# A change to a kernel

A Trainium2 kernel in raw Bass. Each change is traced through the code before it is run; then its result is given, and at the end why.

## The inputs

The reference program's inputs, by name, type and shape:

~~~text
dense_ctx: float32 [512, 16]
ids: int32 [512, 26]
tbl_0: float32 [12500, 32]
tbl_1: float32 [12500, 32]
tbl_2: float32 [1000, 32]
tbl_3: float32 [125000, 32]
tbl_4: float32 [12500, 32]
tbl_5: float32 [125000, 32]
tbl_6: float32 [1000, 32]
tbl_7: float32 [1000, 32]
tbl_8: float32 [12500, 32]
tbl_9: float32 [1000, 32]
tbl_10: float32 [1250, 32]
tbl_11: float32 [12500, 32]
tbl_12: float32 [125000, 32]
tbl_13: float32 [125000, 32]
tbl_14: float32 [1250, 32]
tbl_15: float32 [125000, 32]
tbl_16: float32 [1000, 32]
tbl_17: float32 [12500, 32]
tbl_18: float32 [1250, 32]
tbl_19: float32 [125000, 32]
tbl_20: float32 [12500, 32]
tbl_21: float32 [1250, 32]
tbl_22: float32 [125000, 32]
tbl_23: float32 [1250, 32]
tbl_24: float32 [1250, 32]
tbl_25: float32 [1250, 32]
W_top1: float32 [272, 512]
b_top1: float32 [512]
W_top2: float32 [512, 256]
b_top2: float32 [256]
W_top3: float32 [256, 1]
L0_rec_W1: float32 [128, 26, 26]
L0_rec_b1: float32 [128]
L0_rec_W2: float32 [128, 128, 26]
L0_rec_b2: float32 [128]
~~~

## The kernel

This version passes the check below.

~~~python
from contextlib import ExitStack
import numpy as np
import concourse.bass as bass
from concourse import mybir
F32 = mybir.dt.float32
I32 = mybir.dt.int32
ALU = mybir.AluOpType
ACT = mybir.ActivationFunctionType
P = 128
EMB = 32
FIELDS = 26
NB, NA = 8, 10
A0 = 2 * NB
SHIFTS = NA // 2
WRAP = SHIFTS - 1
PB = [sum(2 * (NB - e) for e in range(d)) for d in range(NB + 1)]
PA = PB[NB]
PHALF = PA + SHIFTS * NA
PONE = PHALF + NA // 2
PBC = PONE + 1
PAIRS = PBC + NB * NB
assert PONE == P - 1 and A0 + NA == FIELDS
ONE = FIELDS
JW = FIELDS + 1
J1 = NA + 1
H = 128
BATCH = 512
TILES = BATCH // P
QUADS = 4
GROUPS = P // QUADS
GSTEP = 8
STEPS = GROUPS // GSTEP
GBANK = 4
NBANK = GBANK * QUADS
NSTEP = GSTEP * QUADS
GPROD = 4
PRODS = GROUPS // GPROD
COL_B = PAIRS
COL_A = COL_B + A0
PCOLS = COL_A + NA + WRAP
M1 = PAIRS - P + A0
X_A = PAIRS
X_CB = X_A + A0 * NA
X_AB = X_CB + NB * NB
X_AC = X_AB + NA * NB
X_BC = X_AC + NA * NB
WCOLS = X_BC + NB * NB
CROSS_A = A0 * NA
CROSS_B = NB * NB + 2 * NA * NB
GRAM = NA // 2
GSLOTS = 3
BANDS = [(64, 0, 3, 0), (96, 3, 3, 0), (0, 6, 2, 1), (32, 8, 2, 1)]
K1 = 96 + A0
ORDER = [2, 6, 7, 9, 16, 10, 14, 0, 1, 3, 4, 5, 8, 11, 12, 13, 18, 23, 15, 17, 19, 20, 21, 22, 24, 25]
PARTS = [(0, A0, COL_B), (A0, 23, COL_A), (23, FIELDS, COL_A + 23 - A0)]
PACE = [0, 0, 0, 0, 0, 1, 1, 2, 3, 4, 5, 6, 7, 8, 9, 9, 10, 12, 13, 14]
WINDOW = 3
SMALL = [0, 1, 2, 3, 4, 5, 6, 16, 17]
CHUNKS = [8, 8, 8, 8, 8, 10, 10, 10, 10]
MAXC = max(CHUNKS)
SPLACE = [EMB * sum(CHUNKS[:e]) for e in range(len(SMALL) + 1)]
PICKS = [(0, 2), (2, 4), (4, 5), (5, 6), (6, 7), (7, 8), (8, 9)]
SHALF = 5
CROWS = P
CBITS = 7
PICKED = [7, 3, 3, 3]
FIRST = [sum(PICKED[:t]) for t in range(TILES + 1)]
NEEDS = [[sum(SMALL[e0] < PARTS[part][1] for e0, _ in PICKS[:n]) for part in range(3)] for n in PICKED]
def looked(t):
    return PICKS[PICKED[t] - 1][1]
def gathered(t, part):
    return [f for f in range(*PARTS[part][0:2]) if f not in SMALL[:looked(t)]]
GATHERS = [(t, part, f) for t in range(TILES) for part in range(3) for f in gathered(t, part)]
def in_ring(k):
    return sum(t > 0 and i % WINDOW == k % WINDOW for i, (t, _, _) in enumerate(GATHERS[:k]))
LOOKED = {1: [(), (), (0, 1), (2,)], 2: [(), (0,), (1,), (2,)]}
WARM = 22
D_CTX = 16
N_TOP1 = 512
N_TOP2 = 256
MT1 = N_TOP1 // P
MT2 = N_TOP2 // P
RING = [3, 4, 5, 0, 1, 2]
W2PARTS = [(0, 8), (8, 16), (16, 26)]
SETUP = [("fold", j, 4) for j in range(0, A0, 4)] + [("fold", j, 2) for j in range(A0, FIELDS, 2)]
SETUP += [("ctB", x, 2) for x in range(0, A0, 2)]
SETUP += [("ctA", x, min(3, NA - x)) for x in range(0, NA, 3)]
SETUP += [("v0", j, min(4, FIELDS - j)) for j in range(A0, FIELDS, 4)]
SETUP += [("v1", x, min(4, NA - x)) for x in range(0, NA, 4)]
SETUP += [("v0", j, 4) for j in range(0, A0, 4)]
DONE = {kind: q + 1 for q, (kind, first, n) in enumerate(SETUP)}
FOLDS = DONE["fold"]
CROSSES = DONE["ctA"]
HIGH = CROSSES + 3
J2 = list(range(A0, FIELDS)) + list(range(A0))
HOME = [RING[q % len(RING)] for q in range(CROSSES)] + [0, 1, 2] + [3, 4, 0] + [3, 4, 0, 2]
FREE = [max([p + 1 for p in range(q) if HOME[p] == HOME[q]], default=0) for q in range(len(SETUP))]
BEHIND = {1: 0, 2: 1, 3: 2, 4: 3, 5: 4, 6: 5, 7: 6}
def dlrm_tower(nc, io, tables, out):
    with ExitStack() as ctx:
        def sb(name, shape, dt=F32):
            return ctx.enter_context(nc.sbuf_tensor(name, shape, dt))
        def sem(name):
            return ctx.enter_context(nc.semaphore(name))
        w1p = sb("w1p", [P, 2, WCOLS])
        w1t = sb("w1t", [P, 2, 1 + GSLOTS, H])
        w2t = sb("w2t", [P, FIELDS, H])
        wt1 = sb("wt1", [P, 2, N_TOP1])
        wt1c = sb("wt1c", [D_CTX, N_TOP1])
        wt2 = sb("wt2", [P, MT1, N_TOP2])
        vec = sb("vec", [P, 9])
        dctx = sb("dctx", [D_CTX, BATCH])
        ident = sb("ident", [P, P])
        quad = sb("quad", [P, QUADS])
        b2x32 = sb("b2x32", [P, 1])
        w1s = sb("w1s", [P, WCOLS])
        z1w = sb("z1w", [P, 1 + GSLOTS, H])
        ct_a = sb("ct_a", [P, NA, CROSS_A])
        ct_b = sb("ct_b", [P, A0, CROSS_B])
        fold_b = sb("fold_b", [P, A0, P])
        fold_a = sb("fold_a", [P, NA, PAIRS])
        v0 = sb("v0", [P, FIELDS, H])
        v1 = sb("v1", [P, GRAM, H])
        idx = sb("idx", [P, TILES, FIELDS], I32)
        idb = sb("idb", [P, 2, len(SMALL) * P], I32)
        onehot = idb[:].bitcast(F32)
        place_of = sb("place_of", [P, 1], I32)
        placef_of = sb("placef_of", [P, 1])
        chunk_no = sb("chunk_no", [P, MAXC], I32)
        chunkf = sb("chunkf", [P, MAXC])
        small = sb("small", [P, SPLACE[-1]])
        part_of = sb("part_of", [P, TILES, FIELDS], I32)
        partf = sb("partf", [P, TILES, FIELDS])
        chosen = sb("chosen", [P, TILES, len(SMALL), MAXC])
        picked = w1p[:, 0, 0:512]
        rows = [sb(f"rows{t}", [P, FIELDS, EMB]) for t in range(TILES)]
        prod = sb("prod", [P, GROUPS, PCOLS])
        diag = sb("diag", [P, GROUPS, QUADS, JW])
        t0 = sb("t0", [P, JW, P])
        t1 = sb("t1", [P, GRAM + GSLOTS, P])
        z = [sb(f"z{i}", [P, P]) for i in range(2)]
        h1 = sb("h1", [P, MT1, P])
        ones = h1[:, 0, :]
        h2 = sb("h2", [P, MT2, P])
        y = sb("y", [1, BATCH])
        bank = [ctx.enter_context(nc.psum_tensor(f"bank{i}", [P, 512], F32)) for i in range(8)]
        Z1, Z2 = bank[2], bank[1]
        L1 = [bank[3], bank[4], bank[5], bank[0]]
        L2, L3 = bank[1:3], bank[5]
        factors = [bank[6][:].rearrange("p (g f) -> p g f", f=A0),
                   bank[7][:, 0:GROUPS * NA].rearrange("p (g f) -> p g f", f=NA)]
        def slot_of(j):
            return (j + NB) % A0
        def home(q):
            return bank[HOME[q]]
        def arrive(pick):
            return bank[7 - pick % 2]
        s_idx = sem("s_idx")
        s_got0 = [sem(f"s_got0_{part}") for part in range(3)]
        s_got = [sem(f"s_got{i}") for i in range(WINDOW)]
        s_w1p, s_w1t, s_vec, s_wt = (sem(n) for n in ("s_w1p", "s_w1t", "s_vec", "s_wt"))
        s_idb = [sem(f"s_idb{t}") for t in range(TILES)]
        s_small = [sem(f"s_small{i}") for i in range(2)]
        s_w2 = [sem(f"s_w2{i}") for i in range(len(W2PARTS))]
        s_iota = sem("s_iota")
        s_oh = sem("s_oh")
        s_ch = sem("s_ch")
        s_em = sem("s_em")
        s_pick = sem("s_pick")
        s_sum = sem("s_sum")
        s_diag = sem("s_diag")
        s_late = sem("s_late")
        s_ident = sem("s_ident")
        s_w1s = sem("s_w1s")
        s_z1w = sem("s_z1w")
        s_pad = sem("s_pad")
        s_dv = sem("s_dv")
        s_cross = sem("s_cross")
        s_su = sem("s_su")
        s_sf = sem("s_sf")
        s_turn = [sem(f"s_turn{i}") for i in range(3)]
        s_dup = sem("s_dup")
        s_fac = [sem(f"s_fac{i}") for i in range(3)]
        s_pa = sem("s_pa")
        s_pb = sem("s_pb")
        s_m0 = sem("s_m0")
        s_m1 = sem("s_m1")
        s_e0 = sem("s_e0")
        s_e1 = sem("s_e1")
        s_eg = sem("s_eg")
        s_z1 = sem("s_z1")
        s_z2 = sem("s_z2")
        s_z1s = sem("s_z1s")
        s_z2s = sem("s_z2s")
        s_l1 = sem("s_l1")
        s_h1 = sem("s_h1")
        s_l2 = sem("s_l2")
        s_h2 = sem("s_h2")
        s_l3 = sem("s_l3")
        s_y = sem("s_y")
        s_out = sem("s_out")
        def bands(s):
            m1 = bank[3 * (s % 2) + 2]
            n = slice(s * NSTEP, (s + 1) * NSTEP)
            return [(t1[p0:p0 + A0, GRAM + slot:GRAM + slot + nb, n],
                     m1[64:64 + A0, 0:NSTEP * J1].rearrange("p (n j) -> p j n", n=NSTEP)[:, b:b + nb])
                    for p0, b, nb, slot in BANDS]
        block = ctx.enter_context(nc.Block())
        @block.sync
        def _(sp):
            sp.dma_start(idx[:], io["ids"]).then_inc(s_idx, 16)
            sp.dma_start(idb[:, 0, :], on_all(io["idt"], 0)).then_inc(s_idb[0], 16)
            sp.dma_start(small[:, 0:SPLACE[SHALF]], io["small"][:, 0:SPLACE[SHALF]]).then_inc(s_small[0], 16)
            sp.dma_start(small[:, SPLACE[SHALF]:], io["small"][:, SPLACE[SHALF]:]).then_inc(s_small[1], 16)
            (j0, j1), got = W2PARTS[-1], s_w2[-1]
            sp.dma_start(w2t[:, j0:j1, :], io["w2t"][:, j0:j1, :]).then_inc(got, 16)
            sp.dma_start(idb[:, 1, 0:looked(1) * P], on_all(io["idt"], 1)).then_inc(s_idb[1], 16)
            sp.wait_ge(s_m0, 1)
            sp.dma_start(w1t[:], io["w1t"]).then_inc(s_w1t, 16)
            sp.wait_ge(s_m0, 2)
            sp.dma_start(wt1[:], io["W_top1"][0:2 * H, :].rearrange("(c p) n -> p c n", p=P)).then_inc(s_wt, 16)
            sp.dma_start(wt1c[:], io["W_top1"][2 * H:2 * H + D_CTX, :]).then_inc(s_wt, 16)
            sp.wait_ge(s_m0, 3)
            sp.dma_start(wt2[:], io["W_top2"].rearrange("(c p) n -> p c n", p=P)).then_inc(s_wt, 16)
            for t in range(2, TILES):
                sp.wait_ge(s_em, FIRST[t - 1])
                sp.dma_start(idb[:, t % 2, 0:looked(t) * P], on_all(io["idt"], t)).then_inc(s_idb[t], 16)
            sp.wait_ge(s_y, TILES)
            sp.dma_start(out.rearrange("(o b) c -> o (b c)", o=1), y[:]).then_inc(s_out, 16)
            sp.wait_ge(s_out, 16)
        @block.gpsimd
        def _(pool):
            nc.gpsimd.memset(ones, 1.0).then_inc(s_ident, 1)
            pool.wait_ge(s_ident, 1)
            nc.gpsimd.affine_select(out=ident[:], in_=ones, compare_op=ALU.is_equal, fill=0.0, base=0,
                                    pattern=[[-1, P]], channel_multiplier=1).then_inc(s_ident, 1)
            nc.gpsimd.iota(place_of[:], pattern=[[0, 1]], base=0, channel_multiplier=1).then_inc(s_iota, 1)
            nc.gpsimd.iota(chunk_no[:], pattern=[[1, MAXC]], base=0, channel_multiplier=0).then_inc(s_iota, 1)
            pool.wait_ge(s_idx, 16)
            for k, (t, part, f) in enumerate(GATHERS):
                if k < len(PACE):
                    if PACE[k]:
                        pool.wait_ge(s_sf, PACE[k])
                else:
                    pool.wait_ge(s_got[k % WINDOW], 16 * in_ring(k))
                pool.indirect_dma_start(
                    rows[t][:, f, :], None, tables[f],
                    bass.IndirectOffsetOnAxis(ap=idx[:, t, f:f + 1], axis=0)).then_inc(
                        s_got[k % WINDOW] if t else s_got0[part], 16)
        @block.tensor
        def _(pe):
            pe.wait_ge(s_ident, 2)
            for _ in range(WARM):
                nc.tensor.matmul(bank[7][:, 0:P], ident[:], ident[:], start=True, stop=True)
            def look_up(t, pick):
                e0, e1 = PICKS[pick]
                ps = arrive(pick)
                if pick == 0:
                    pe.wait_ge(s_oh, t + 1)
                if t == 0 and e0 in (0, SHALF):
                    pe.wait_ge(s_small[e0 // SHALF], 16)
                if t and pick == 0:
                    pe.wait_ge(s_pb, t * PRODS)
                if t or pick >= 2:
                    pe.wait_ge(s_pick, FIRST[t] + pick - 1)
                for e in range(e0, e1):
                    c = slice(SPLACE[e] - SPLACE[e0], SPLACE[e + 1] - SPLACE[e0])
                    mm = nc.tensor.matmul(ps[:, c], onehot[:, t % 2, e * P:(e + 1) * P],
                                          small[:, SPLACE[e]:SPLACE[e + 1]], start=True, stop=True)
                mm.then_inc(s_em, 1)
            def make(q):
                kind, x0, n = SETUP[q]
                ps = home(q)
                if FREE[q]:
                    pe.wait_ge(s_sf, FREE[q])
                if kind == "fold":
                    if x0 == 0:
                        pe.wait_ge(s_w1s, 1)
                    for i, (j0, j1) in enumerate(W2PARTS):
                        if x0 == j0:
                            pe.wait_ge(s_w2[i], 16)
                    width = P if x0 < A0 else PAIRS
                    for i in range(n):
                        mm = nc.tensor.matmul(ps[:, i * width:(i + 1) * width], w2t[:, x0 + i, :], w1s[:, 0:width],
                                              start=True, stop=True)
                elif kind == "ctB":
                    c0 = X_CB if x0 < NB else X_AB
                    for i in range(n):
                        mm = nc.tensor.matmul(ps[:, i * CROSS_B:(i + 1) * CROSS_B], w2t[:, x0 + i, :],
                                              w1s[:, c0:c0 + CROSS_B], start=True, stop=True)
                elif kind == "ctA":
                    for i in range(n):
                        mm = nc.tensor.matmul(ps[:, i * CROSS_A:(i + 1) * CROSS_A], w2t[:, A0 + x0 + i, :],
                                              w1s[:, X_A:X_A + CROSS_A], start=True, stop=True)
                elif kind == "v0":
                    if x0 in (0, A0):
                        pe.wait_ge(s_cross, 1 if x0 else 2)
                    for i in range(n):
                        j = x0 + i
                        weights = fold_a[:, j - A0, 0:P] if j >= A0 else fold_b[:, slot_of(j), :]
                        mm = nc.tensor.transpose(ps[:, i * H:(i + 1) * H], weights, ident[:])
                elif kind == "v1":
                    for i in range(n):
                        mm = nc.tensor.transpose(ps[0:64, i * H:(i + 1) * H], fold_a[:, x0 + i, P:PAIRS], ident[:])
                mm.then_inc(s_su, 1)
            def step(t, s):
                b0 = 3 * (s % 2)
                if s == 0:
                    pe.wait_ge(s_pa, 2 * t + 1)
                    if t == 0:
                        pe.wait_ge(s_late, 1)
                        pe.wait_ge(s_sf, CROSSES - 4)
                    pe.wait_ge(s_diag, (t + 1) * len(PARTS) - 1)
                if s == STEPS // 2:
                    pe.wait_ge(s_pa, 2 * t + 2)
                if t == 0 and s == 1:
                    pe.wait_ge(s_sf, CROSSES)
                if s >= 2:
                    pe.wait_ge(s_e0, t * STEPS + s - 1)
                for g in range(GSTEP):
                    G = s * GSTEP + g
                    if G % GPROD == 0:
                        pe.wait_ge(s_pb, t * PRODS + G // GPROD + 1)
                    if t and s == 0 and g == GBANK:
                        pe.wait_ge(s_h2, t * MT2)
                    m0 = bank[b0 + g // GBANK][:].rearrange("p (g r j) -> p g r j", g=GBANK, r=QUADS)
                    mm = nc.tensor.matmul(m0[:, g % GBANK, :, 0:JW], prod[:, G, 0:P], diag[:, G, :, :], start=True, stop=True)
                mm.then_inc(s_m0, 1)
                if t == 0 and s == 0:
                    pe.wait_ge(s_sf, CROSSES - 3)
                if t and s == 1:
                    pe.wait_ge(s_y, t)
                if s >= 2:
                    pe.wait_ge(s_e1, t * STEPS + s - 1)
                    pe.wait_ge(s_eg, t * STEPS + s - 1)
                for g in range(GSTEP):
                    G = s * GSTEP + g
                    m1 = bank[b0 + 2][0:M1, 0:NSTEP * J1].rearrange("p (g r j) -> p g r j", g=GSTEP, r=QUADS)
                    mm = nc.tensor.matmul(m1[:, g], prod[:, G, P:P + M1], diag[:, G, :, A0:], start=True, stop=True)
                mm.then_inc(s_m1, 1)
            def z2(j0, j1, end=False):
                for j in range(j0, j1):
                    mm = nc.tensor.matmul(Z2[:, 0:P], v0[:, J2[j], :], t0[:, J2[j], :], start=j == 0,
                                          stop=end and j == j1 - 1)
                if end:
                    mm.then_inc(s_z2, 1)
            def z2_low(t, end):
                pe.wait_ge(s_e1, (t + 1) * STEPS)
                for x in range(GRAM):
                    mm = nc.tensor.matmul(Z2[:, 0:P], v1[:, x, :], t1[:, x, :], start=False, stop=end and x == GRAM - 1)
                if end:
                    mm.then_inc(s_z2, 1)
            def z1():
                nc.tensor.matmul(Z1[:, 0:P], z1w[:, 0, :], t0[:, ONE, :], start=True, stop=False)
                for x in range(GSLOTS):
                    mm = nc.tensor.matmul(Z1[:, 0:P], z1w[0:K1, 1 + x, :], t1[0:K1, GRAM + x, :], start=False,
                                          stop=x == GSLOTS - 1)
                mm.then_inc(s_z1, 1)
            def chunk(m):
                return slice(m * P, (m + 1) * P)
            def layer1(t):
                for m in range(MT1):
                    if m == MT1 - 1:
                        pe.wait_ge(s_z2s, t + 1)
                    nc.tensor.matmul(L1[m][:, 0:P], wt1c[:, chunk(m)], dctx[:, t * P:(t + 1) * P], start=True, stop=False)
                for m in range(MT1):
                    nc.tensor.matmul(L1[m][:, 0:P], wt1[:, 1, chunk(m)], z[1][:], start=False, stop=False)
                pe.wait_ge(s_z1s, t + 1)
                for m in range(MT1):
                    mm = nc.tensor.matmul(L1[m][:, 0:P], wt1[:, 0, chunk(m)], z[0][:], start=False, stop=True)
                    mm.then_inc(s_l1, 1)
            def layer2(t):
                for c in range(MT1):
                    pe.wait_ge(s_h1, t * MT1 + c + 1)
                    for m in range(MT2):
                        mm = nc.tensor.matmul(L2[m][:, 0:P], wt2[:, c, chunk(m)], h1[:, c, :], start=c == 0,
                                              stop=c == MT1 - 1)
                        if c == MT1 - 1:
                            mm.then_inc(s_l2, 1)
            def layer3(t):
                for c in range(MT2):
                    pe.wait_ge(s_h2, t * MT2 + c + 1)
                    mm = nc.tensor.matmul(L3[0:1, 0:P], vec[:, 7 + c:8 + c], h2[:, c, :], start=c == 0, stop=c == MT2 - 1)
                mm.then_inc(s_l3, 1)
            for q in range(CROSSES):
                make(q)
                if q in BEHIND:
                    look_up(0, BEHIND[q])
            for s in range(STEPS):
                step(0, s)
            look_up(1, 0)
            look_up(1, 1)
            pe.wait_ge(s_e0, STEPS - 1)
            pe.wait_ge(s_e1, STEPS - 1)
            pe.wait_ge(s_eg, STEPS - 1)
            for q in range(CROSSES, HIGH):
                make(q)
            pe.wait_ge(s_e0, STEPS)
            for q in range(HIGH, DONE["v1"]):
                make(q)
            pe.wait_ge(s_sf, HIGH)
            z2(0, NA)
            look_up(1, 2)
            for q in range(DONE["v1"], len(SETUP)):
                make(q)
            pe.wait_ge(s_sf, DONE["v1"])
            z2_low(0, False)
            pe.wait_ge(s_sf, len(SETUP))
            z2(NA, FIELDS, True)
            pe.wait_ge(s_eg, STEPS)
            pe.wait_ge(s_pad, 1)
            pe.wait_ge(s_z1w, 1)
            pe.wait_ge(s_vec, 32)
            pe.wait_ge(s_wt, 48)
            z1()
            layer1(0)
            layer2(0)
            for t in range(1, TILES):
                more = t < TILES - 1
                for s in range(STEPS):
                    step(t, s)
                    if s == 0:
                        layer3(t - 1)
                    if more:
                        for pick in LOOKED[t][s]:
                            look_up(t + 1, pick)
                pe.wait_ge(s_e0, (t + 1) * STEPS)
                z2(0, FIELDS)
                z2_low(t, True)
                pe.wait_ge(s_eg, (t + 1) * STEPS)
                z1()
                layer1(t)
                layer2(t)
            layer3(TILES - 1)
        @block.scalar
        def _(act):
            act.dma_start(w1p[:], io["w1p"]).then_inc(s_w1p, 16)
            for i, (j0, j1) in enumerate(W2PARTS[:-1]):
                act.dma_start(w2t[:, j0:j1, :], io["w2t"][:, j0:j1, :]).then_inc(s_w2[i], 16)
            act.dma_start(vec[:], io["vec"]).then_inc(s_vec, 16)
            act.dma_start(dctx[:], io["dctx"]).then_inc(s_vec, 16)
            def take(q):
                kind, x0, n = SETUP[q]
                ps = home(q)
                act.wait_ge(s_su, q + 1)
                if kind == "fold" and x0 < A0:
                    ins = nc.scalar.copy(fold_b[:, slot_of(x0):slot_of(x0) + n, :].rearrange("p j q -> p (j q)"),
                                         ps[:, 0:n * P])
                elif kind == "fold":
                    ins = nc.scalar.copy(fold_a[:, x0 - A0:x0 - A0 + n, :].rearrange("p j q -> p (j q)"),
                                         ps[:, 0:n * PAIRS])
                elif kind == "ctB":
                    ins = nc.scalar.copy(ct_b[:, x0:x0 + n, :].rearrange("p x c -> p (x c)"), ps[:, 0:n * CROSS_B])
                elif kind == "ctA":
                    ins = nc.scalar.copy(ct_a[:, x0:x0 + n, :].rearrange("p x c -> p (x c)"), ps[:, 0:n * CROSS_A])
                elif kind == "v0":
                    ins = nc.scalar.copy(v0[:, x0:x0 + n, :], ps[:, 0:n * H].rearrange("p (j h) -> p j h", h=H))
                elif kind == "v1":
                    src = ps[0:64, 0:n * H].rearrange("p (j h) -> p j h", h=H)
                    slot = x0 // 2
                    nc.scalar.copy(v1[0:64, slot:slot + n // 2, :], src[:, 0:n:2, :])
                    ins = nc.scalar.copy(v1[64:P, slot:slot + n // 2, :], src[:, 1:n:2, :])
                ins.then_inc(s_sf, 1)
            def evict(t):
                for s in range(STEPS):
                    b0 = 3 * (s % 2)
                    act.wait_ge(s_m0, t * STEPS + s + 1)
                    if s == 0 and t:
                        act.wait_ge(s_z1, t)
                    n0 = s * NSTEP
                    for b in range(GSTEP // GBANK):
                        src = bank[b0 + b][:].rearrange("p (n j) -> p j n", n=NBANK)[:, 0:JW]
                        n = n0 + b * NBANK
                        ins = nc.scalar.copy(t0[:, :, n:n + NBANK], src)
                    ins.then_inc(s_e0, 1)
                    if s == 0 and t:
                        copy_y(t - 1)
                    act.wait_ge(s_m1, t * STEPS + s + 1)
                    def low(p0, slots, js):
                        src = bank[b0 + 2][0:64, 0:NSTEP * J1].rearrange("p (n j) -> p j n", n=NSTEP)[:, js]
                        dst = t1[p0:p0 + 64, slots, n0:n0 + NSTEP]
                        return nc.scalar.copy(dst, src)
                    low(0, slice(0, GRAM), slice(0, NA, 2))
                    low(64, slice(0, GRAM), slice(1, NA, 2))
                    low(0, slice(GRAM, GRAM + 1), slice(NA, J1)).then_inc(s_e1, 1)
                    if t == 0 and s < STEPS - 1:
                        put_bands(s)
            def put_bands(s):
                for dst, src in bands(s):
                    ins = nc.scalar.copy(dst, src)
                ins.then_inc(s_eg, 1)
            def spread(t, part):
                f0, f1, col = PARTS[part]
                act.wait_ge(s_turn[part], t + 1)
                for r in range(QUADS):
                    ins = nc.scalar.activation(diag[:, :, r, f0:f1], prod[:, :, col:col + f1 - f0], ACT.Identity,
                                               scale=quad[:, r:r + 1])
                ins.then_inc(s_diag, 1)
            def take_factor(t, part):
                f0, f1, col = PARTS[part]
                act.wait_ge(s_turn[part], t + 1)
                act.wait_ge(s_pick, FIRST[t + 1] - (part == 0))
                nc.scalar.copy(factors[part][:, :, 0:f1 - f0], prod[:, :, col:col + f1 - f0]).then_inc(s_fac[part], 1)
                if part == 1:
                    nc.scalar.copy(prod[:, :, COL_A + NA:COL_A + NA + WRAP],
                                   prod[:, :, COL_A:COL_A + WRAP]).then_inc(s_dup, 1)
            def relu1(t):
                for m in range(MT1):
                    act.wait_ge(s_l1, t * MT1 + m + 1)
                    nc.scalar.activation(h1[:, m, :], L1[m][:, 0:P], ACT.Relu, bias=vec[:, 1 + m:2 + m]).then_inc(s_h1, 1)
            def relu2(t):
                for m in range(MT2):
                    act.wait_ge(s_l2, t * MT2 + m + 1)
                    nc.scalar.activation(h2[:, m, :], L2[m][:, 0:P], ACT.Relu, bias=vec[:, 5 + m:6 + m]).then_inc(s_h2, 1)
            def copy_y(t):
                act.wait_ge(s_l3, t + 1)
                nc.scalar.copy(y[0:1, t * P:(t + 1) * P].rearrange("p (r g) -> p r g", r=QUADS),
                               L3[0:1, 0:P].rearrange("p (g r) -> p r g", r=QUADS)).then_inc(s_y, 1)
            for q in range(FOLDS + 1):
                take(q)
            spread(0, 0)
            for q in range(FOLDS + 1, CROSSES - 6):
                take(q)
            spread(0, 1)
            for q in range(CROSSES - 6, CROSSES):
                take(q)
            evict(0)
            for q in range(CROSSES, HIGH):
                take(q)
            put_bands(STEPS - 1)
            for q in range(HIGH, len(SETUP)):
                take(q)
            act.wait_ge(s_vec, 32)
            for t in range(TILES):
                more = t < TILES - 1
                if t:
                    evict(t)
                if more and t == 0:
                    take_factor(t + 1, 0)
                if more:
                    spread(t + 1, 0)
                if more and t:
                    take_factor(t + 1, 0)
                if more:
                    take_factor(t + 1, 1)
                if more and t:
                    spread(t + 1, 1)
                act.wait_ge(s_z2, t + 1)
                nc.scalar.activation(z[1][:], Z2[:, 0:P], ACT.Identity, bias=b2x32[:, 0:1]).then_inc(s_z2s, 1)
                act.wait_ge(s_z1, t + 1)
                nc.scalar.copy(z[0][:], Z1[:, 0:P]).then_inc(s_z1s, 1)
                if more and t == 0:
                    spread(t + 1, 1)
                relu1(t)
                if more:
                    spread(t + 1, 2)
                relu2(t)
            copy_y(TILES - 1)
        @block.vector
        def _(dve):
            chain = [0]
            def link(ins):
                chain[0] += 1
                ins.then_inc(s_dv, 1)
            def linked():
                dve.wait_ge(s_dv, chain[0])
            link(nc.vector.memset(prod[:, :, PONE], 1.0))
            link(nc.vector.memset(quad[:], 0.0))
            link(nc.vector.memset(diag[:, :, :, PARTS[2][0]:JW], 0.0))
            linked()
            for r in range(QUADS):
                nc.vector.memset(quad[32 * r:32 * r + 32, r:r + 1], 1.0)
                link(nc.vector.memset(diag[32 * r:32 * r + 32, :, r, ONE], 1.0))
            def one_hot(t):
                dve.wait_ge(s_idb[t], 16)
                n = looked(t) * P
                link(nc.vector.tensor_scalar(idb[:, t % 2, 0:n], idb[:, t % 2, 0:n], CROWS - 1, None, ALU.bitwise_and))
                linked()
                nc.vector.tensor_scalar(onehot[:, t % 2, 0:n], idb[:, t % 2, 0:n], placef_of[:, 0:1], None,
                                        ALU.is_equal).then_inc(s_oh, 1)
            link(nc.vector.memset(t1[:, GRAM:GRAM + GSLOTS, :], 0.0))
            dve.wait_ge(s_iota, 2)
            link(nc.vector.tensor_copy(placef_of[:], place_of[:]))
            link(nc.vector.tensor_copy(chunkf[:], chunk_no[:]))
            linked()
            dve.wait_ge(s_idx, 16)
            link(nc.vector.tensor_scalar(part_of[:], idx[:], CBITS, None, ALU.logical_shift_right))
            linked()
            link(nc.vector.tensor_copy(partf[:], part_of[:]))
            dve.wait_ge(s_w1p, 16)
            nc.vector.tensor_tensor(w1s[:], w1p[:, 0, :], w1p[:, 1, :], ALU.add).then_inc(s_w1s, 1)
            linked()
            for e0, e1 in ((0, SMALL.index(A0)), (SMALL.index(A0), len(SMALL))):
                f0, n = SMALL[e0], e1 - e0
                ins = nc.vector.tensor_tensor(chosen[:, :, e0:e1, :],
                                              with_dims(partf[:, 0, f0:f0 + 1], (FIELDS, TILES), (1, n), (0, MAXC)),
                                              with_dims(chunkf[:], (0, TILES), (0, n), (1, MAXC)), ALU.is_equal)
            ins.then_inc(s_ch, 1)
            one_hot(0)
            def pick(t, i):
                e0, e1 = PICKS[i]
                n, cs = e1 - e0, CHUNKS[e0]
                width = n * EMB * cs
                if t == 0 and i == 0:
                    dve.wait_ge(s_ch, 1)
                dve.wait_ge(s_em, FIRST[t] + i + 1)
                if t or i:
                    dve.wait_ge(s_sum, FIRST[t] + i)
                nc.vector.tensor_tensor(
                    picked[:, 0:width].rearrange("p (f k c) -> p f k c", f=n, c=cs),
                    arrive(i)[:, 0:width].rearrange("p (f k c) -> p f k c", f=n, c=cs),
                    with_dims(chosen[:, t, e0, 0:1], (MAXC, n), (0, EMB), (1, cs)), ALU.mult).then_inc(s_pick, 1)
                dve.wait_ge(s_pick, FIRST[t] + i + 1)
                nc.vector.tensor_reduce(rows[t][:, SMALL[e0]:SMALL[e0] + n, :],
                                        picked[:, 0:width].rearrange("p (f k c) -> p f k c", f=n, c=cs),
                                        mybir.AxisListType.X, ALU.add).then_inc(s_sum, 1)
            def turn(t, part):
                f0, f1, col = PARTS[part]
                if t == 0:
                    dve.wait_ge(s_got0[part], 16 * len(gathered(0, part)))
                else:
                    end = 1 + max(k for k, (tile, p, _) in enumerate(GATHERS) if (tile, p) == (t, part))
                    for k in range(end, end + WINDOW):
                        dve.wait_ge(s_got[k % WINDOW], 16 * in_ring(k))
                dve.wait_ge(s_sum, FIRST[t] + NEEDS[t][part])
                if t and part == 0:
                    dve.wait_ge(s_m1, t * STEPS)
                nc.vector.transpose(prod[:, :, col:col + f1 - f0].rearrange("p g f -> p f g"),
                                    rows[t][:, f0:f1, :]).then_inc(s_turn[part], 1)
            def first_factors(part):
                f0, f1, col = PARTS[part]
                dve.wait_ge(s_turn[part], 1)
                nc.vector.tensor_copy(factors[part][:, :, 0:f1 - f0], prod[:, :, col:col + f1 - f0]).then_inc(s_fac[part], 1)
                if part == 1:
                    nc.vector.tensor_copy(prod[:, :, COL_A + NA:COL_A + NA + WRAP],
                                          prod[:, :, COL_A:COL_A + WRAP]).then_inc(s_dup, 1)
            def lows(t, half):
                dve.wait_ge(s_fac[0], t + 1)
                n = GROUPS // 2
                products_low(nc.vector, prod, factors[0], half * n, n).then_inc(s_pa, 1)
            def lasts(t, half):
                dve.wait_ge(s_fac[2], t + 1)
                for s in range(half * PRODS // 2, (half + 1) * PRODS // 2):
                    products_last(nc.vector, prod, factors[1], s * GPROD, GPROD).then_inc(s_pb, 1)
            def products(t):
                f0, f1, col = PARTS[2]
                if t:
                    lows(t, 0)
                turn(t, 2)
                dve.wait_ge(s_fac[1], t + 1)
                dve.wait_ge(s_dup, t + 1)
                dve.wait_ge(s_turn[2], t + 1)
                nc.vector.tensor_copy(factors[1][:, :, f0 - A0:f1 - A0], prod[:, :, col:col + f1 - f0]).then_inc(s_fac[2], 1)
                if t == 0:
                    for r in range(QUADS):
                        q = slice(32 * r, 32 * r + 32)
                        ins = nc.vector.tensor_copy(diag[q, :, r, f0:f1], prod[q, :, col:col + f1 - f0])
                    ins.then_inc(s_late, 1)
                lasts(t, 0)
                lows(t, 1)
                lasts(t, 1)
            def take_bands(t, s):
                if t and s == 0:
                    dve.wait_ge(s_z1, t)
                dve.wait_ge(s_m1, t * STEPS + s + 1)
                for dst, src in bands(s):
                    ins = nc.vector.tensor_copy(dst, src)
                ins.then_inc(s_eg, 1)
            def add(terms, second, last):
                if second:
                    linked()
                for dest, *term in terms:
                    if term[second] is not None:
                        ins = nc.vector.tensor_tensor(dest, dest, term[second], ALU.add)
                if last:
                    ins.then_inc(s_cross, 1)
                else:
                    link(ins)
            linked()
            for i in range(PICKED[0]):
                pick(0, i)
            dve.wait_ge(s_vec, 32)
            nc.vector.tensor_scalar(b2x32[:], vec[:, 0:1], float(EMB), None, ALU.mult).then_inc(s_pad, 1)
            turn(0, 0)
            first_factors(0)
            lows(0, 0)
            turn(0, 1)
            first_factors(1)
            products(0)
            one_hot(1)
            dve.wait_ge(s_sf, DONE["ctB"])
            terms = last_terms(fold_a, ct_b)
            add(terms, 0, False)
            add(terms, 1, True)
            dve.wait_ge(s_sf, DONE["ctA"])
            terms = low_terms(fold_b, ct_a, ct_b)
            add(terms, 0, False)
            add(terms, 1, True)
            for i in range(PICKED[1]):
                pick(1, i)
            dve.wait_ge(s_w1t, 16)
            nc.vector.tensor_tensor(z1w[:], w1t[:, 0, :, :], w1t[:, 1, :, :], ALU.add).then_inc(s_z1w, 1)
            turn(1, 0)
            turn(1, 1)
            products(1)
            for t in range(1, TILES - 1):
                take_bands(t, 0)
                one_hot(t + 1)
                for s in range(1, STEPS):
                    take_bands(t, s)
                    for i in LOOKED[t][s]:
                        pick(t + 1, i)
                turn(t + 1, 0)
                turn(t + 1, 1)
                products(t + 1)
            for s in range(STEPS):
                take_bands(TILES - 1, s)
def on_all(ids, t):
    return bass.AP(tensor=ids.tensor, offset=ids.offset + t * len(SMALL) * P, ap=[[0, P], [1, looked(t) * P]])
def with_dims(ap, *dims):
    return bass.AP(tensor=ap.tensor, offset=ap.offset, ap=[list(ap.ap[0])] + [list(d) for d in dims])
def last_terms(fold_a, ct_b):
    terms = []
    side = NB * CROSS_B + X_AC - X_AB - (X_AB - X_CB)
    for d in range(NB):
        n = NB - d
        ab = X_AB - X_CB
        terms.append((with_dims(fold_a[:, 0, PB[d]:], (n, 2), (PAIRS, NA), (1, n)),
                      with_dims(ct_b[:, d, ab:], (side, 2), (NB, NA), (CROSS_B + 1, n)),
                      with_dims(ct_b[:, 0, ab + d:], (side, 2), (NB, NA), (CROSS_B + 1, n)) if d else None))
    terms.append((with_dims(fold_a[:, 0, PBC:], (PAIRS, NA), (NB, NB), (1, NB)),
                  with_dims(ct_b[:, 0, X_AC - X_CB:], (NB, NA), (CROSS_B, NB), (1, NB)),
                  with_dims(ct_b[:, NB, 0:], (NB, NA), (1, NB), (CROSS_B, NB))))
    return terms
def low_terms(fold_b, ct_a, ct_b):
    terms = []
    side = NB * CROSS_B + X_BC - X_AB
    for d in range(NB):
        n = NB - d
        terms.append((with_dims(fold_b[:, 0, PB[d]:], (NB * P + n, 2), (P, NB), (1, n)),
                      with_dims(ct_b[:, d, 0:], (side, 2), (NB, NB), (CROSS_B + 1, n)),
                      with_dims(ct_b[:, 0, d:], (side, 2), (NB, NB), (CROSS_B + 1, n)) if d else None))
    for d in range(SHIFTS + 1):
        col = PA + d * NA
        for i, n, up in ((0, NA - d, d), (NA - d, d, d - NA)):
            if d == SHIFTS:
                n = n if i == 0 else 0
            if n:
                terms.append((with_dims(fold_b[:, 0, col + i:], (P, A0), (1, n)),
                              with_dims(ct_a[:, i + up, i:], (NA, A0), (CROSS_A + 1, n)),
                              with_dims(ct_a[:, i, i + up:], (NA, A0), (CROSS_A + 1, n)) if d else None))
    return terms
def products_low(eng, prod, factor, g0, groups):
    g = slice(g0, g0 + groups)
    for d in range(NB):
        n = NB - d
        eng.tensor_tensor(prod[:, g, PB[d]:PB[d + 1]].rearrange("p g (c i) -> p g c i", c=2),
                          with_dims(factor[:, g, 0:], (A0, groups), (NB, 2), (1, n)),
                          with_dims(prod[:, g0, COL_B + d:], (PCOLS, groups), (NB, 2), (1, n)), ALU.mult)
    return eng.tensor_tensor(prod[:, g, PBC:PAIRS].rearrange("p g (b c) -> p g b c", c=NB),
                             with_dims(factor[:, g, 0:], (A0, groups), (1, NB), (0, NB)),
                             with_dims(prod[:, g0, COL_B + NB:], (PCOLS, groups), (0, NB), (1, NB)), ALU.mult)
def products_last(eng, prod, factor, g0, groups):
    g = slice(g0, g0 + groups)
    eng.tensor_tensor(prod[:, g, PA:PHALF].rearrange("p g (d i) -> p g d i", i=NA),
                      with_dims(factor[:, g, :], (NA, groups), (0, SHIFTS), (1, NA)),
                      with_dims(prod[:, g, COL_A:], (PCOLS, groups), (1, SHIFTS), (1, NA)), ALU.mult)
    return eng.tensor_tensor(prod[:, g, PHALF:PONE], factor[:, g, 0:NA // 2],
                             prod[:, g, COL_A + SHIFTS:COL_A + 2 * SHIFTS], ALU.mult)
def pair_columns():
    cols = [None] * WCOLS
    for d in range(NB):
        for c in range(2):
            for i in range(NB - d):
                cols[PB[d] + c * (NB - d) + i] = (c * NB + i, c * NB + i + d)
    for d in range(SHIFTS):
        for i in range(NA):
            cols[PA + d * NA + i] = (A0 + i, A0 + (i + d) % NA)
    for i in range(NA // 2):
        cols[PHALF + i] = (A0 + i, A0 + i + SHIFTS)
    first, second, last = range(NB), range(NB, A0), range(A0, FIELDS)
    blocks = [(PBC, first, second), (X_A, list(second) + list(first), last), (X_CB, second, first),
              (X_AB, last, first), (X_AC, last, second), (X_BC, first, second)]
    for at, outer, inner in blocks:
        for k, (i, l) in enumerate((i, l) for i in outer for l in inner):
            cols[at + k] = (i, l)
    return cols
def layouts(inputs):
    f = {n: np.asarray(inputs[n]) for n in inputs if not n.startswith("tbl_")}
    W1, W2 = f["L0_rec_W1"][:, ORDER][:, :, ORDER], f["L0_rec_W2"][:, :, ORDER]
    ids = f["ids"][:, ORDER]
    small = np.zeros((CROWS, SPLACE[-1]), np.float32)
    for e, j in enumerate(SMALL):
        table = np.zeros((CHUNKS[e] * CROWS, EMB), np.float32)
        rows = np.asarray(inputs[f"tbl_{ORDER[j]}"])
        table[0:len(rows)] = rows
        small[:, SPLACE[e]:SPLACE[e + 1]] = table.reshape(CHUNKS[e], CROWS, EMB).transpose(1, 2, 0).reshape(CROWS, -1)
    cols = pair_columns()
    w1p = np.zeros((P, 2, WCOLS), np.float32)
    for c, pair in enumerate(cols):
        if pair is None:
            w1p[:, 0, c] = f["L0_rec_b1"]
            continue
        i, l = pair
        w1p[:, 0, c] = W1[:, i, l]
        if i != l:
            w1p[:, 1, c] = W1[:, l, i]
    w1t = np.zeros((P, 2, 1 + GSLOTS, H), np.float32)
    w1t[:, :, 0, :] = w1p[:, :, 0:P].transpose(2, 1, 0)
    w1t[0:64, :, 1, :] = w1p[:, :, P:PAIRS].transpose(2, 1, 0)
    for p0, b, nb, slot in BANDS:
        for k in range(nb):
            w1t[p0:p0 + A0, 0, 1 + slot + k, :] = W1[:, 0:A0, A0 + b + k].T
            w1t[p0:p0 + A0, 1, 1 + slot + k, :] = W1[:, A0 + b + k, 0:A0].T
    vec = np.concatenate([f["L0_rec_b2"].reshape(1, P), f["b_top1"].reshape(MT1, P), f["b_top2"].reshape(MT2, P),
                          f["W_top3"].reshape(MT2, P)]).T
    return {
        "ids": ids.reshape(TILES, P, FIELDS).transpose(1, 0, 2),
        "idt": ids[:, SMALL].reshape(TILES, P, len(SMALL)).transpose(0, 2, 1).reshape(1, -1),
        "small": small,
        "w1p": w1p,
        "w1t": w1t,
        "w2t": W2.transpose(1, 2, 0),
        "vec": vec,
        "dctx": f["dense_ctx"].reshape(TILES, QUADS, GROUPS, D_CTX).transpose(3, 0, 2, 1).reshape(D_CTX, BATCH),
        "W_top1": f["W_top1"],
        "W_top2": f["W_top2"],
    }
def kernel(**inputs):
    import concourse.bacc as _bacc
    from concourse.bass_utils import run_bass_kernel_spmd as _run
    nc = _bacc.Bacc("TRN2", target_bir_lowering=False, num_devices=1)
    laid = layouts(inputs)
    laid.update({f"tbl_{i}": np.asarray(inputs[f"tbl_{ORDER[i]}"]) for i in sorted({f for _, _, f in GATHERS})})
    arrays, aps = {}, {}
    for name, a in laid.items():
        a = np.ascontiguousarray(a)
        arrays[f"in_{name}_dram"] = a
        aps[name] = nc.dram_tensor(f"in_{name}_dram", a.shape, mybir.dt.from_np(a.dtype), kind="ExternalInput").ap()
    out = nc.dram_tensor("out_0_dram", (BATCH, 1), F32, kind="ExternalOutput").ap()
    dlrm_tower(nc, aps, [aps.get(f"tbl_{i}") for i in range(FIELDS)], out)
    r = _run(nc, [arrays], core_ids=[0])
    return r.results[0]["out_0_dram"]
~~~

## The check

Each version is built for the chip and then run in the instruction-level simulator with its race detector on. The run must end, and the outputs must be finite and agree with the reference within bounds. A version can fail by a data race, a semaphore race, a deadlock, NaN or inf, wrong values, a read of memory that it has not written, or a refusal by the build. The simulator fills memory that was never written with NaN and refuses most reads of bytes that still belong to an earlier tile.

## Change 1, to the kernel above

~~~diff
--- before.py
+++ after.py
@@ -63,14 +63,15 @@
 SHALF = 5
 CROWS = P
 CBITS = 7
-PICKED = [7, 3, 3, 3]
+PICKED = [7, 5, 3, 3]
 FIRST = [sum(PICKED[:t]) for t in range(TILES + 1)]
-NEEDS = [[sum(SMALL[e0] < PARTS[part][1] for e0, _ in PICKS[:n]) for part in range(3)] for n in PICKED]
+NEEDS = [[max((i + 1 for i in range(n) if SMALL[PICKS[i][0]] in range(*PARTS[part][0:2])), default=0)
+          for part in range(3)] for n in PICKED]
 def looked(t):
     return PICKS[PICKED[t] - 1][1]
 def gathered(t, part):
     return [f for f in range(*PARTS[part][0:2]) if f not in SMALL[:looked(t)]]
-GATHERS = [(t, part, f) for t in range(TILES) for part in range(3) for f in gathered(t, part)]
+GATHERS = [(t, part, f) for t in range(TILES) for part in ((1, 0, 2) if t else (0, 1, 2)) for f in gathered(t, part)]
 def in_ring(k):
     return sum(t > 0 and i % WINDOW == k % WINDOW for i, (t, _, _) in enumerate(GATHERS[:k]))
 LOOKED = {1: [(), (), (0, 1), (2,)], 2: [(), (0,), (1,), (2,)]}
@@ -388,8 +389,6 @@
                     look_up(0, BEHIND[q])
             for s in range(STEPS):
                 step(0, s)
-            look_up(1, 0)
-            look_up(1, 1)
             pe.wait_ge(s_e0, STEPS - 1)
             pe.wait_ge(s_e1, STEPS - 1)
             pe.wait_ge(s_eg, STEPS - 1)
@@ -400,13 +399,20 @@
                 make(q)
             pe.wait_ge(s_sf, HIGH)
             z2(0, NA)
-            look_up(1, 2)
+            look_up(1, 0)
+            look_up(1, 1)
+            pe.wait_ge(s_sf, DONE["v1"])
+            z2_low(0, False)
             for q in range(DONE["v1"], len(SETUP)):
                 make(q)
-            pe.wait_ge(s_sf, DONE["v1"])
-            z2_low(0, False)
-            pe.wait_ge(s_sf, len(SETUP))
-            z2(NA, FIELDS, True)
+            look_up(1, 2)
+            look_up(1, 3)
+            for q in range(DONE["v1"], len(SETUP)):
+                pe.wait_ge(s_sf, q + 1)
+                j0 = NA + SETUP[q][1]
+                z2(j0, j0 + 4, q == len(SETUP) - 1)
+                if q == DONE["v1"] + 1:
+                    look_up(1, 4)
             pe.wait_ge(s_eg, STEPS)
             pe.wait_ge(s_pad, 1)
             pe.wait_ge(s_z1w, 1)
@@ -489,13 +495,14 @@
                 for dst, src in bands(s):
                     ins = nc.scalar.copy(dst, src)
                 ins.then_inc(s_eg, 1)
-            def spread(t, part):
+            def spread(t, part, r0=0, r1=QUADS):
                 f0, f1, col = PARTS[part]
                 act.wait_ge(s_turn[part], t + 1)
-                for r in range(QUADS):
+                for r in range(r0, r1):
                     ins = nc.scalar.activation(diag[:, :, r, f0:f1], prod[:, :, col:col + f1 - f0], ACT.Identity,
                                                scale=quad[:, r:r + 1])
-                ins.then_inc(s_diag, 1)
+                if r1 == QUADS:
+                    ins.then_inc(s_diag, 1)
             def take_factor(t, part):
                 f0, f1, col = PARTS[part]
                 act.wait_ge(s_turn[part], t + 1)
@@ -528,29 +535,28 @@
             for q in range(CROSSES, HIGH):
                 take(q)
             put_bands(STEPS - 1)
-            for q in range(HIGH, len(SETUP)):
+            for q in range(HIGH, DONE["v1"]):
+                take(q)
+            spread(1, 1)
+            for q in range(DONE["v1"], len(SETUP)):
                 take(q)
             act.wait_ge(s_vec, 32)
             for t in range(TILES):
                 more = t < TILES - 1
                 if t:
                     evict(t)
-                if more and t == 0:
-                    take_factor(t + 1, 0)
-                if more:
-                    spread(t + 1, 0)
                 if more and t:
-                    take_factor(t + 1, 0)
+                    spread(t + 1, 1)
                 if more:
                     take_factor(t + 1, 1)
-                if more and t:
-                    spread(t + 1, 1)
+                    take_factor(t + 1, 0)
+                    spread(t + 1, 0, 0, QUADS // 2)
                 act.wait_ge(s_z2, t + 1)
                 nc.scalar.activation(z[1][:], Z2[:, 0:P], ACT.Identity, bias=b2x32[:, 0:1]).then_inc(s_z2s, 1)
                 act.wait_ge(s_z1, t + 1)
                 nc.scalar.copy(z[0][:], Z1[:, 0:P]).then_inc(s_z1s, 1)
-                if more and t == 0:
-                    spread(t + 1, 1)
+                if more:
+                    spread(t + 1, 0, QUADS // 2, QUADS)
                 relu1(t)
                 if more:
                     spread(t + 1, 2)
@@ -622,7 +628,8 @@
                     end = 1 + max(k for k, (tile, p, _) in enumerate(GATHERS) if (tile, p) == (t, part))
                     for k in range(end, end + WINDOW):
                         dve.wait_ge(s_got[k % WINDOW], 16 * in_ring(k))
-                dve.wait_ge(s_sum, FIRST[t] + NEEDS[t][part])
+                if NEEDS[t][part]:
+                    dve.wait_ge(s_sum, FIRST[t] + NEEDS[t][part])
                 if t and part == 0:
                     dve.wait_ge(s_m1, t * STEPS)
                 nc.vector.transpose(prod[:, :, col:col + f1 - f0].rearrange("p g f -> p f g"),
@@ -692,26 +699,27 @@
             terms = last_terms(fold_a, ct_b)
             add(terms, 0, False)
             add(terms, 1, True)
+            turn(1, 1)
             dve.wait_ge(s_sf, DONE["ctA"])
             terms = low_terms(fold_b, ct_a, ct_b)
             add(terms, 0, False)
             add(terms, 1, True)
             for i in range(PICKED[1]):
                 pick(1, i)
+            turn(1, 0)
             dve.wait_ge(s_w1t, 16)
             nc.vector.tensor_tensor(z1w[:], w1t[:, 0, :, :], w1t[:, 1, :, :], ALU.add).then_inc(s_z1w, 1)
-            turn(1, 0)
-            turn(1, 1)
             products(1)
             for t in range(1, TILES - 1):
                 take_bands(t, 0)
                 one_hot(t + 1)
                 for s in range(1, STEPS):
                     take_bands(t, s)
+                    if s == 1:
+                        turn(t + 1, 1)
                     for i in LOOKED[t][s]:
                         pick(t + 1, i)
                 turn(t + 1, 0)
-                turn(t + 1, 1)
                 products(t + 1)
             for s in range(STEPS):
                 take_bands(TILES - 1, s)
~~~

### Trace

1. Hunks in order.
 - `PICKED[1]` goes from 3 to 5. `NEEDS` becomes the last pick inside a part's own range. `GATHERS` for t>0 goes part 1, 0, 2. These touch s_em, s_pick, s_sum, s_got, idb and rows[1].
 - PE tile 0: look_up(1,0..1) moves behind z2(0,NA). z2_low(0) moves ahead of the last makes. look_up(1,2), (1,3) and (1,4) surround a split z2 in bank1.
 - `spread` gains r0/r1, and s_diag rises only when r1 is 4.
 - ACT: spread(1,1) goes between take(v1) and take(v0 low). Later order is spread 1, factor 1, factor 0, half of spread 0, then the other half after the z copies.
 - DVE `turn`: the s_sum wait is skipped when the need is 0. turn(1,1) goes between the two cross adds, turn(1,0) before z1w, and turn(t+1,1) behind take_bands(t,1).

2. Constants. PA=72, PONE=127, PBC=128, PAIRS=192, COL_B=192, COL_A=208, PCOLS=222, M1=80. FIRST=[0,7,12,15,18]. SETUP: folds 0..8, ctB 9..16, ctA 17..20, high v0 21..23, v1 24..26, low v0 27..30. So CROSSES=21, HIGH=24, DONE["v1"]=27, length 31.

3. NEEDS. Tile 0 gives [5,7,0], tile 1 [5,0,0], tiles 2 and 3 [3,0,0]. Does part 1 of tile 1 hold looked-up fields? looked(1)=7 covers fields 0..6 only. Fields 16 and 17 are then in gathered(1,1), so part 1 comes wholly from DMA. Part 2 never has a small field. The skipped waits guard nothing.

4. Gathers. Tile 0 has 17 (9+5+3). Tile 1 has part 1 at k=17..23, part 0 (fields 7..15) at 24..32, part 2 at 33..35. Tile 2 begins at 36. k=17,18,19 are paced by s_sf 12,13,14 and are the first on s_got[2],[0],[1]. k=20 waits s_got[2]>=16. From there each gather waits for every earlier one on its semaphore, so partial counts of two DMAs never mix. turn(1,1) has end=24: it waits 32 on s_got[0] (18,21), 32 on s_got[1] (19,22) and 48 on s_got[2] (17,20,23). All seven are covered exactly.

5. Lookup banks. Tile 1 picks 0..4 use banks 7,6,7,6,7. Pick 0 waits s_pb>=8, so tile 0's factors in both banks have been read. Pick 2 waits s_pick>=8, pick 3 >=9, pick 4 >=10: each is the multiply of the pick two back. take_factor(1,1) writes bank7 after s_pick>=12 (pick 4 read). take_factor(1,0) writes bank6 and needs 11 (pick 3 read). Tile 2 has 15 and 14 for its three picks. No bank is shared by two engines at once.

6. idb. The tile 1 load and one_hot(1) cover looked(1)*P=896 entries, all that picks 0..4 use. The reload of slot 1 for tile 3 waits s_em>=12, the last tile 1 lookup. Slot 0 waits s_em>=7. `chosen` has entries 0..8 for every tile. Pick 3 has width 320 and one bank holds 512. Closed.

7. Does turn(1,1), without the s_m1 wait, overwrite data still being read? It writes prod columns 208..214. PE reads `prod[:, G, 0:P]` and `prod[:, G, P:P + M1]`, up to column 207, so PE is outside. On ACT, spread(0,1) reads those columns with no direct wait from DVE. DVE did wait `s_sf >= DONE["ctB"]`=17. ACT issues spread(0,1) before take(15) and take(16), and the Trainium skill's PSUM page calls the ScalarE queue strict FIFO, so take(16)'s increment follows the spread. DVE's own products_last(0) reads are earlier on its queue, with linked waits in between.

8. The same question for turn(2,1), after take_bands(1,1). That waited s_m1>=6, hence step(1,0) passed `s_diag` >=5. Tile 0 gives 2, then spread(1,1) gives 3, the second half of spread(1,0) gives 4, spread(1,2) gives 5. take_factor(1,1) and its duplicate copy precede these last ones on ACT. All ACT readers of columns 208..214 are done. Tile 3 repeats it with 8. DVE's products(1) waited s_dup>=2, and its own reads are earlier on its queue, with the linked wait of one_hot(2) in between.

9. diag. spread(1,1) rewrites fields 16..22, which tile 0's matmuls read. ACT issues it after evict(0), which waits s_m1>=4, after the last matmul. In the loop spread(t+1,1) follows evict(t), with the same wait. The half spread leaves s_diag untouched, and three increments remain for each tile after tile 0; step(1,0) needs 5 and step(2,0) 8, so no partial part can be read.

10. turn(1,0) still waits s_m1>=4 before the COL_B write and before lows(1,0) overwrites the pair columns. Its s_sum target is 12, the last of five picks. turn(2,0) likewise follows s_m1>=8 and s_sum 15. The later products waits on s_fac, s_dup and s_turn[2] remain. The wrap copy of tile 1 needs s_turn[1]>=2 and s_pick>=12, behind DVE's tile 0 products.

11. Z2. z2(0,NA) starts bank1 after s_sf>=24, so take(22) has emptied it. z2_low(0) waits s_sf>=27 and s_e1>=4, so v1 and t1 are complete. Makes 27..30 go to banks 3,4,0,2 with FREE 25,26,27,24; none is bank1. The new loop waits 28,29,30,31 and runs z2 over 10..13, 14..17, 18..21, 22..25. J2 maps these to v0 0..15, the four slots each take wrote. Only j=0 has start, and j=25 stops and increments s_z2. Lookups between them start groups in banks 6 and 7 only, so the has_written bits of bank1 survive.

12. Is there a wait cycle? PE look_up(1,0) needs s_oh 2, s_pb 8, s_pick 6: all on DVE before turn(1,1). z2_low needs take(24..26), which ACT issues before spread(1,1). spread(1,1) needs turn(1,1), which needs s_sf>=17 and gathers to 23, and those need s_sf<=14. make(27) needs s_cross 2, after turn(1,1) on DVE; s_sf 21 is long met. look_up(1,3) needs s_pick 9, met by pick(1,1). s_sf 28 needs take(27), free after spread(1,1). look_up(1,4) then lets s_pick reach 12. ACT's take_factor(1,1) comes after take(30), and PE needs only s_sf 29 before look_up(1,4). turn(1,0) and z1w need gathers and loads only, then z1 runs. No loop.

13. Later tiles. turn(2,1) may stall DVE on gathers 36..42, but Pool waits only on its own semaphores. PE's step(1,3) needs s_eg>=7-1=6... step(1,3) in fact computes t*STEPS+s-1=6, met by take_bands(1,1) before the turn. take_factor(2,0) needs turn(2,0), which needs look_up(2,2), issued in step 3 before PE reaches z2. s_z2 and s_z1 are met by PE without ACT's second half spread. Closed.

14. Weighing. No read loses its producer, all counts match the new FIRST, and the bank and queue orders hold. The riskiest new access is turn(1,1) writing columns that spread(0,1) reads; `dve.wait_ge(s_sf, DONE["ctB"])` closes it through ACT's queue order. The remaining doubt is the race detector's treatment of that indirect order. The forecast is a pass.

Verdict before the run: it passes the check (chance of passing: 91 in 100).

### Result

The version passed the check. It also gave the right result on a Trainium2 chip.

## Why change 1 passed

A near version deadlocked:

~~~text
DeadlockException: Deadlock detected!
simulate(): machine quiescent with 60 timeline(s) still parked — deadlock:
  core 0 I-1320: parked on SemWait { wait: SyncWait { sync_type: semaphore, id: 137, ant_name: Some("s_turn1"), wait_mode: sem_ge_imm, wait_value: Some(2), wait_reg: None }, receive_overhead_ns: 8 }
  core 0 I-1713: parked on SemWait { wait: SyncWait { sync_type: semaphore, id: 125, ant_name: Some("s_sum"), wait_mode: sem_ge_imm, wait_value: Some(12), wait_reg: None }, receive_overhead_ns: 7 }
[cut]
~~~

From that version to this one:

~~~diff
--- before.py
+++ after.py
@@ -66,5 +66,6 @@
 PICKED = [7, 5, 3, 3]
 FIRST = [sum(PICKED[:t]) for t in range(TILES + 1)]
-NEEDS = [[sum(SMALL[e0] < PARTS[part][1] for e0, _ in PICKS[:n]) for part in range(3)] for n in PICKED]
+NEEDS = [[max((i + 1 for i in range(n) if SMALL[PICKS[i][0]] in range(*PARTS[part][0:2])), default=0)
+          for part in range(3)] for n in PICKED]
 def looked(t):
     return PICKS[PICKED[t] - 1][1]
@@ -628,5 +629,6 @@
                     for k in range(end, end + WINDOW):
                         dve.wait_ge(s_got[k % WINDOW], 16 * in_ring(k))
-                dve.wait_ge(s_sum, FIRST[t] + NEEDS[t][part])
+                if NEEDS[t][part]:
+                    dve.wait_ge(s_sum, FIRST[t] + NEEDS[t][part])
                 if t and part == 0:
                     dve.wait_ge(s_m1, t * STEPS)
~~~

The risky place is `turn(1, 1)`, which the change moves ahead of `for i in range(PICKED[1]): pick(1, i)` on the same DVE queue. Any s_sum wait in it above tile 0's total of 7 could be met only by `tensor_reduce` instructions queued behind it.

The new `NEEDS` is the position of the last pick whose first field lies in the part's own range, or 0 if there is none. For tile 1 the five picks start at fields 0, 2, 4, 5 and 6, so part 1 needs 0. Its fields 16 to 22 all come from gathers 17 to 23, which the s_got waits cover.

The near version kept `sum(SMALL[e0] < PARTS[part][1] ...)`. All five starts are below 23, so part 1 needed 5 and `turn(1, 1)` waited for 7 + 5 = 12. That is the value on which I-1713 is parked, likely this turn. I-1320 waits for s_turn1 at 2, likely ACT's `spread(1, 1)`. In the kernel before the change the cumulative count was harmless, because `turn(1, 1)` followed the picks.

The `NEEDS` line alone removes the cycle: without the new `if`, the wait would be for 7, already reached (not run).

The column overwrite is also ordered. The wait for `DONE["ctB"]`, 17, requires `take(16)`, queued behind `spread(0, 1)` on ScalarE, which a skill page calls strict FIFO. The rule on s_sum follows from the code; the message confirms the count.

The trace in hindsight. The forecast was right. Step 3 decided it, with part 1 of tile 1 needing 0; step 12 used this when it listed what `turn(1, 1)` waits for, though the hazard of its place before the picks was never named.

Step 12 is false in two places. "turn(1,0) and z1w need gathers and loads only": `turn(1, 0)` also waits for s_sum at 12 and s_m1 at 4, as step 10 says. "PE needs only s_sf 29 before look_up(1,4)": that lookup also waits for s_pick at 7 + 4 - 1 = 10. All three waits are met, so the conclusion stands.

The simulator pass settles step 14's doubt about the race detector and the indirect order through s_sf.

To carry over. When a consumer is moved ahead of producers on its own in-order queue, recompute every semaphore target it waits for. A cumulative count can include increments that its data does not need and that are now queued behind it.
